# A change to a kernel

A Trainium2 kernel in raw Bass. Each change is traced through the code before it is run; then its result is given, and at the end why.

## The inputs

From the reference program:

~~~python
kernel_name = 'mk_lm_tower_d1_tok_ids2048_r4_417db0'
~~~

The reference program's inputs, by name, type and shape:

~~~text
x: int32 [32, 128]
L0_tok_weight: float32 [32000, 512]
L0_tok_lora_A: float32 [16, 32000]
L0_tok_lora_B: float32 [512, 16]
L0_tok_magnitude: float32 [512]
L0_attn_w_q: float32 [512, 512]
L0_attn_w_k: float32 [512, 512]
L0_attn_w_v: float32 [512, 512]
L0_attn_w_o: float32 [512, 512]
L0_ffn_Wr: float32 [8, 512]
L0_ffn_Wg: float32 [8, 352, 512]
L0_ffn_Wu: float32 [8, 352, 512]
L0_ffn_Wd: float32 [8, 512, 352]
L0_ffn_Wsg: float32 [704, 512]
L0_ffn_Wsu: float32 [704, 512]
L0_ffn_Wsd: float32 [512, 704]
~~~

## The kernel

This version passes the check below. Parts that the changes do not touch are left out, as marked.

~~~python
from contextlib import ExitStack
import concourse.bass as bass
from concourse import mybir
F32 = mybir.dt.float32
F32R = mybir.dt.float32r
BF16 = mybir.dt.bfloat16
I32 = mybir.dt.int32
U32 = mybir.dt.uint32
ALU = mybir.AluOpType
ACT = mybir.ActivationFunctionType
X_AXIS = mybir.AxisListType.X
P = 128
SEQS, T = 32, 128
D = 512
KT = D // P
HEADS, DH = 16, 32
# ... lines 17 to 20 left out
EXPERTS, TOP = 8, 2
# ... lines 22 to 27 left out
HALF = CHUNK // 2
SEQ_GROUP = 4
assert CHUNKS == SEQS
def after(eng, semaphore, value):
    if not isinstance(value, int) or value > 0:
        eng.wait_ge(semaphore, value)
# ... lines 34 to 41 left out
def embed(nc, ids, table, table_c, lora_a, lora_a_t, lora_b_t, magnitude_t, attn_ws, H, rows_i, h_in, wT, w_scale, S_bc, ident, ones):
    with ExitStack() as ctx:
# ... lines 44 to 47 left out
        def sem(name):
            return ctx.enter_context(nc.semaphore(name))
# ... lines 50 to 63 left out
        part = sb("part", [P, 2, KT])
        total = sb("total", [P, KT])
        root = sb("root", [P, KT])
        half = sb("half", [P, KT])
# ... lines 68 to 92 left out
        def _(sp):
# ... lines 94 to 121 left out
        def _(pool):
# ... lines 123 to 130 left out
            def gather(i):
                after(pool, gathered[i % SEQ_GROUP], 16 * (i // SEQ_GROUP))
                at = bass.IndirectOffsetOnAxis(ap=rows_i[:, i:i + 1], axis=0)
# ... lines 134 to 154 left out
        def _(act):
# ... lines 156 to 199 left out
        def _(dve):
# ... lines 201 to 246 left out
            def trip(g):
                first = isinstance(g, int) and g == 0
# ... lines 249 to 282 left out
        def _(pe):
# ... lines 284 to 286 left out
            def lora_half(g, half):
# ... lines 288 to 290 left out
                at = slice(half * D // 2, (half + 1) * D // 2)
                for j in range(SEQ_GROUP):
                    mm = pe.matmul(lora_ps[j][:, at], a_group_t[DH * j:DH * (j + 1), :], b_rep[DH * j:DH * (j + 1), at], start=True, stop=True)
                if half:
                    mm.then_inc(lora_done, 1)
            def products(c, g, q):
                pe.wait_ge(a_lo, 4 + c + 1)
                for k in range(KT):
                    pe.wait_ge(added, c * KT + k + 1)
                    for h in range(2):
                        mm = pe.matmul(norm_ps[k % 2][:, h, 0:HALF], b_split[:, k * P:(k + 1) * P],
# ... lines 302 to 326 left out
            for k in range(KT):
                pe.wait_ge(diagonal, k + 1)
                mm = pe.matmul(misc_ps[:, k * P:(k + 1) * P], ones[:, :], diag[:, k, :], start=(k == 0), stop=(k == KT - 1),
# ... lines 330 to 337 left out
def attend(nc, table, packed, w_stage, router_t, x2_dram, x2T_dram, H, rows_i, h_in, wT, w_scale, S_bc, ident, ones, gate_values, gate_experts):
    with ExitStack() as ctx:
# ... lines 340 to 345 left out
        def sem(name):
            return ctx.enter_context(nc.semaphore(name))
# ... lines 348 to 365 left out
        QT = pair("QT", [P, KT, T])
        K_T = pair("K_T", [P, KT, T])
# ... lines 368 to 391 left out
        S = ps("S", [P, GROUPS, 512])
        bank = [ps(f"bank{i}", [P, 512]) for i in range(4)]
# ... lines 394 to 413 left out
        PROBS_BANK = (1, 0, 1, 2)
# ... lines 415 to 425 left out
        def _(sp):
            sp.dma_start(wr[:, :, :], router_t.rearrange("(k p) e -> p k e", p=P)).then_inc(w_in, 16)
            sp.dma_start(w_stage[:, :], packed[EXPERTS]).then_inc(stage_in, 16)
            def body(ahead, norm, fit, proj, score, out, route):
                if route.yes:
                    sp.wait_ge(x2_done, route.next)
                    sp.dma_start(x2_dram[bass.ds(route.i * T, T), :], x2[route.b][:, :]).then_inc(x2_out[route.b], 16)
                    sp.wait_ge(x2T_done, route.next)
                    sp.dma_start(x2T_dram[bass.ds(route.i, 1), :, :].rearrange("s p d -> (s p) d"),
                                 x2T[route.b][:, :, :].rearrange("p k t -> p (k t)")).then_inc(x2T_out[route.b], 16)
# ... lines 436 to 441 left out
        def _(pool):
# ... lines 443 to 447 left out
            def body(ahead, norm, fit, proj, score, out, route):
                if fit.yes:
                    pool.wait_ge(dequant_done, fit.next)
                    after(pool, spread_done, fit.i - 1)
                    pool.tensor_tensor(diag[fit.b][:, :], ident[:, :], dequant[fit.b][:, 0:1].to_broadcast([P, P]), ALU.mult).then_inc(diag_done, 1)
                    pool.wait_ge(diag_done, fit.next)
                if norm.yes:
                    pool.wait_ge(moments_done, norm.next)
                    after(pool, y_done, norm.i)
                    pool.tensor_tensor(rstd[norm.b][:, 0:1], moments[norm.b][:, 1:2], eps[:, :], ALU.add).then_inc(eps_added, 1)
                    pool.wait_ge(eps_added, norm.next)
                    pool.tensor_tensor(rstd[norm.b][:, 1:2], rstd[norm.b][:, 0:1], minus_half[:, :], ALU.pow).then_inc(rstd_done, 1)
                    pool.wait_ge(rstd_done, norm.next)
                if out.yes:
                    pool.wait_ge(moments2_done, out.next)
                    pool.tensor_tensor(rstd2[:, 0:1], moments2[:, 1:2], eps[:, :], ALU.add).then_inc(eps2_added, 1)
                    pool.wait_ge(eps2_added, out.next)
                    after(pool, x2_done, out.i)
                    pool.tensor_tensor(rstd2[:, 1:2], rstd2[:, 0:1], minus_half[:, :], ALU.pow).then_inc(rstd2_done, 1)
                    pool.wait_ge(rstd2_done, out.next)
                if ahead.yes:
                    if out.yes:
                        pool.wait_ge(x2_done, out.next)
                    pool.wait_ge(h_in[ahead.i % EARLY_ROWS], 16 * (ahead.i // EARLY_ROWS + 1))
                    pool.tensor_tensor(row(H, ahead.i), row(H, ahead.i), S_bc[:, :], ALU.mult).then_inc(rows_scaled, 1)
                    pool.wait_ge(rows_scaled, ahead.next)
                    if EARLY_ROWS <= ahead.i + ROWS_AHEAD < SEQS:
                        add_table_row(pool, table, rows_i, h_in, H, ahead.i + ROWS_AHEAD)
# ... lines 476 to 478 left out
        def _(act):
            def body(ahead, norm, fit, proj, score, out, route):
# ... lines 481 to 529 left out
                if fit.yes:
# ... lines 531 to 535 left out
                    act.activation(scale_bc[:, :], bank[3][:, 0:T], ACT.Copy).then_inc(scale_bc_done, 1)
            steps(act, body)
        @block.vector
        def _(dve):
            dve.tensor_scalar(qk_scale[:, :], w_scale[:, 0:1], w_scale[:, 1:2], DH**-0.5, ALU.mult, ALU.mult).then_inc(dve_const, 1)
# ... lines 541 to 547 left out
            def body(ahead, norm, fit, proj, score, out, route):
# ... lines 549 to 552 left out
                if out.yes:
# ... lines 554 to 556 left out
                    dve.tensor_scalar(dequant2[:, :], absmax2[:, :], QUANT_MIN, 1.0 / QMAX, ALU.max, ALU.mult).then_inc(dequant2_done, 1)
# ... lines 558 to 560 left out
                    dve.tensor_scalar(o_scale[:, :], dequant2[:, :], w_scale[:, 3:4], None, ALU.mult).then_inc(o_scaled, 1)
                bc = scale_bc[:, :].unsqueeze(1).to_broadcast([P, KT, T])
                if proj.yes:
                    dve.wait_ge(scale_bc_done, proj.next)
                    dve.wait_ge(q_done, proj.next)
                    dve.scalar_tensor_tensor(out=QT[proj.b][:, :, :], in0=bank[0][:, :].rearrange("p (k t) -> p k t", k=KT), scalar=qk_scale[:, 0:1],
                                             in1=bc, op0=ALU.mult, op1=ALU.mult).then_inc(QT_done, 1)
# ... lines 568 to 570 left out
                if norm.yes:
                    carry(rows_scaled, norm.next)
                    dve.bn_stats(stats[:, :], row(H, norm.i)).then_inc(stats_done, 1)
                if proj.yes:
                    dve.wait_ge(k_done, proj.next)
                    dve.tensor_tensor(K_T[proj.b][:, :, :], bank[2][:, :].rearrange("p (k t) -> p k t", k=KT), bc, ALU.mult).then_inc(K_scaled, 1)
                if route.yes:
                    dve.wait_ge(logits_done, route.next)
                    dve.tensor_reduce(neg_logit[:, :], bank[3][:, 0:EXPERTS], X_AXIS, ALU.max, negate=True).then_inc(neg_logit_done, 1)
# ... lines 580 to 585 left out
                if out.yes:
# ... lines 587 to 589 left out
                    dve.scalar_tensor_tensor(out=row(H, out.i), in0=bank[2][:, :], scalar=o_scale[:, 0:1], in1=row(H, out.i),
                                             op0=ALU.mult, op1=ALU.add).then_inc(residual_done, 1)
                    carry(residual_done, out.next)
                    dve.bn_stats(stats2[:, :], row(H, out.i)).then_inc(stats2_done, 1)
                if norm.yes:
                    dve.wait_ge(rstd_done, norm.next)
                    after(dve, z_done, norm.i - 1)
                    dve.tensor_scalar(y[norm.b][:, :], row(H, norm.i), moments[norm.b][:, 0:1], rstd[norm.b][:, 1:2], ALU.subtract, ALU.mult).then_inc(y_done, 1)
# ... lines 598 to 600 left out
                if norm.yes:
# ... lines 602 to 605 left out
                    dve.tensor_scalar(dequant[norm.b][:, :], absmax[:, :], QUANT_MIN, 1.0 / QMAX, ALU.max, ALU.mult).then_inc(dequant_done, 1)
                    dve.wait_ge(dequant_done, norm.next)
                    dve.reciprocal(quant[norm.b][:, :], dequant[norm.b][:, :]).then_inc(quant_done, 1)
                if fit.yes:
                    dve.wait_ge(dequant_done, fit.next)
                    after(dve, V_done, fit.i - 1)
                    dve.tensor_scalar(v_scale[fit.b][:, :], dequant[fit.b][:, :], w_scale[:, 2:3], None, ALU.mult).then_inc(v_scaled, 1)
                if route.yes:
# ... lines 614 to 616 left out
                    dve.tensor_scalar(gate[:, :], e_logit[:, :], e_inv[:, 0:1], None, ALU.mult).then_inc(gate_done, 1)
# ... lines 618 to 621 left out
                    dve.tensor_scalar(row(gate_values, route.i), top_v[:, 0:TOP], 1.0, None, ALU.mult).then_inc(gates_kept, 1)
                    dve.wait_ge(top_i_done, route.next)
                    dve.tensor_scalar(row(gate_experts, route.i), top_i[:, 0:TOP], 1.0, None, ALU.mult).then_inc(gates_kept, 1)
                if out.yes:
                    dve.wait_ge(rstd2_done, out.next)
                    after(dve, x2_out[out.b], (out.i // 2) * 16 if isinstance(out.i, int) else (out.i - out.b) * 8)
                    dve.tensor_scalar(x2[out.b][:, :], row(H, out.i), moments2[:, 0:1], rstd2[:, 1:2], ALU.subtract, ALU.mult).then_inc(x2_done, 1)
                if score.yes:
# ... lines 630 to 635 left out
                    dve.tensor_tensor(heads, summed[:, :, :, 0:DH], inv_sum[:, :, :].unsqueeze(3).to_broadcast([P, GROUPS, PER_GROUP, DH]),
                                      ALU.mult).then_inc(attn_done, 1)
# ... lines 638 to 640 left out
        def _(pe):
            pe.wait_ge(const_made, 4)
            pe.wait_ge(w_in, 16)
            def turn(to, tile, identity):
                for k in range(KT):
                    mm = pe.transpose(to[:, k * T:(k + 1) * T], tile[:, k * P:(k + 1) * P], identity[:, :])
                return mm
            def body(ahead, norm, fit, proj, score, out, route):
                def turn_probs(j):
                    pe.wait_ge(exp_done, score.i * GROUPS + j + 1)
                    for m in range(PER_GROUP):
                        mm = pe.transpose(bank[PROBS_BANK[j]][:, m * T:(m + 1) * T], prob[:, j, m * T:(m + 1) * T], ident[:, :])
                    mm.then_inc(prob_turned, 1)
                def heads(j):
                    pe.wait_ge(probT_done, score.i * GROUPS + j + 1)
                    for m in range(PER_GROUP):
                        mm = pe.matmul(S[:, j, m * (DH + 1):(m + 1) * (DH + 1)], probT[:, j, m * T:(m + 1) * T],
                                       VX[score.b][:, j * PER_GROUP + m, :], start=True, stop=True)
                    mm.then_inc(heads_done, 1)
                def project(which, to, done):
                    for m in range(KT):
                        for k in range(KT):
                            mm = pe.matmul(bank[to][:, m * T:(m + 1) * T], wT[which][:, k, m * P:(m + 1) * P], xqT[proj.b][:, k, :],
                                           start=(k == 0), stop=(k == KT - 1))
                    mm.then_inc(done, 1)
# ... lines 666 to 668 left out
                if score.yes:
# ... lines 670 to 672 left out
                    for m in range(KT):
                        for j in range(GROUPS):
                            at = slice(DH * j, DH * (j + 1))
                            mm = pe.matmul(S[:, j, m * T:(m + 1) * T], QT[score.b][at, m, :], K_T[score.b][at, m, :], start=True, stop=True)
                            if m == KT - 1:
                                mm.then_inc(scores_done, 1)
                if route.yes:
                    pe.wait_ge(x2_done, route.next)
                    turn(bank[1], x2[route.b], ident).then_inc(x2_turned, 1)
                if out.yes:
# ... lines 683 to 685 left out
                    turn(bank[0], z2, ident).then_inc(aq_turned, 1)
                if proj.yes:
                    project(1, 2, k_done)
                if route.yes:
# ... lines 690 to 693 left out
                    for k in range(KT):
                        mm = pe.matmul(bank[3][:, 0:EXPERTS], x2T[route.b][:, k, :], wr[:, k, :], start=(k == 0), stop=(k == KT - 1))
                    mm.then_inc(logits_done, 1)
                if score.yes:
                    turn_probs(0)
                if out.yes:
# ... lines 700 to 702 left out
                    for k in range(KT):
                        mm = pe.matmul(bank[2][:, :], aqT[:, k, :], wT[3][:, k, :], start=(k == 0), stop=(k == KT - 1))
                    mm.then_inc(projected, 1)
# ... lines 706 to 713 left out
                if fit.yes:
                    pe.wait_ge(z_done, fit.next)
                    turn(bank[0], z[fit.b], ident).then_inc(xq_turned, 1)
# ... lines 717 to 732 left out
                if fit.yes:
                    pe.wait_ge(xqT_done, fit.next)
                    pe.wait_ge(scale_bc_done, fit.next)
                    for k in range(KT):
                        mm = pe.matmul(bank[3][:, :], xqT[fit.b][:, k, :], wT[2][:, k, :], start=(k == 0), stop=(k == KT - 1))
                    mm.then_inc(v_done, 1)
            steps(pe, body)
ROUTED_F = 352
F_TILES = ((0, 128), (128, 128), (256, 96))
WIDE, NARROW = 64, 32
UP_ORDER = ((0, 128), (128, 128), (256, WIDE), (256 + WIDE, NARROW))
UP_COLS = KT * 2 * ROUTED_F
DOWN_COLS = len(F_TILES) * D
PACKED = UP_COLS + DOWN_COLS
LO_STEPS = (2, 2, 1)
PIECES = ((0, UP_COLS // 2), (UP_COLS // 2, UP_COLS), (UP_COLS, PACKED))
BLOCK = 2 * P
TOKENS = SEQS * T
SHARED_BLOCKS = TOKENS // BLOCK
FULL_BLOCKS = TOP * TOKENS // BLOCK
HALF_BLOCKS = EXPERTS - 1
ROUTED_BLOCKS = FULL_BLOCKS + HALF_BLOCKS
SLOT_TILES = 2 * FULL_BLOCKS + HALF_BLOCKS
def experts(nc, packed, w_stage, x2_dram, x2T_dram, slot_token, y_dram, out, H, ident, ones, gate_values, gate_experts):
    with ExitStack() as ctx:
# ... lines 758 to 761 left out
        def sem(name):
            return ctx.enter_context(nc.semaphore(name))
        w_split = [sb(f"w_split{i}", [P, 2 * PACKED], F32R) for i in range(2)]
        K_COLS, BOTH_FROM, BOTH_TO = 4 * ROUTED_F, 2 * ROUTED_F - 2 * NARROW, 2 * ROUTED_F + 2 * NARROW
        up_all = [w[:, 0:2 * UP_COLS].rearrange("p (k c) -> p k c", k=KT) for w in w_split]
        up_hi = [u[:, :, 0:2 * ROUTED_F] for u in up_all]
        up_narrow = [u[:, :, BOTH_FROM:BOTH_TO] for u in up_all]
        up_lo = [u[:, :, BOTH_TO:K_COLS] for u in up_all]
# ... lines 770 to 777 left out
        xT_hi = [sb(f"xT_hi{i}", [P, KT, BLOCK], F32R) for i in range(2)]
        xT_lo = [sb(f"xT_lo{i}", [P, KT, BLOCK], F32R) for i in range(2)]
        act_g = sb("act_g", [P, 3, BLOCK])
        h = sb("h", [P, 3, BLOCK])
        h_hi = [sb(f"h_hi{i}", [P, 3, BLOCK], F32R) for i in range(2)]
        h_lo = [sb(f"h_lo{i}", [P, 3, BLOCK], F32R) for i in range(2)]
# ... lines 784 to 789 left out
        block_expert = sb("block_expert", [P, ROUTED_BLOCKS], I32)
# ... lines 791 to 794 left out
        E, SE = EXPERTS, EXPERTS * SEQS
# ... lines 796 to 798 left out
        before = early(comb[1], 0, E, SEQS)
# ... lines 800 to 802 left out
        block_no = early(y, 0, ROUTED_BLOCKS, E)
        slot_f = early(y, 512, 1, TOP * SEQS)
        tile_f = early(y, 576, 1, TOP * SEQS)
        block_f = early(y, 640, 1, ROUTED_BLOCKS)
        count = early(y, 700, 1, E)
        count_i = early(y, 708, 1, E, I32)
        past_odd = early(y, 320, HALF_BLOCKS, E)
        odd_no = early(y, 384, 1, HALF_BLOCKS)
# ... lines 811 to 814 left out
        nothing = early(y, 896, 1, SLOT_TILES, I32)
        below = sb("below", [P, P])
        xT_ps = ps("xT_ps", [P, KT, BLOCK])
        up_ps = [ps(f"up_ps{j}", [P, 512]) for j in range(3)]
        down_ps = [ps(f"down_ps{j}", [P, 512]) for j in range(2)]
        route_ps = ps("route_ps", [P, 512])
        made, masked, plan, counted, blocks_known = sem("made"), sem("masked"), sem("plan"), sem("counted"), sem("blocks_known")
        table_zeroed, scattered, table_in = sem("table_zeroed"), sem("scattered"), sem("table_in")
        stage_in = [sem(f"stage_in{i}") for i in range(3)]
        w_hi_done = [sem(f"w_hi_done{i}") for i in range(3)]
        w_lo_done = [sem(f"w_lo_done{i}") for i in range(3)]
        rows_in = [sem(f"rows_in{i}") for i in range(2)]
# ... lines 827 to 843 stand in the diff
            return 1 if kind == "H" else 2
        def split(tile, kind):
            return tile[:, :, 0:tiles(kind) * P].rearrange("p k (r t) -> p k r t", r=tiles(kind))
        def turned(odd, kind):
            return split(xT_ps, kind) if kind in ("B", "H") else xr[odd][:, :, :].rearrange("p r (k t) -> p k r t", k=KT)
        def w_buffer(odd, kind):
            return (odd + 1) % 2 if kind in ("B", "H") else 0
        def each_block(eng, body, after_first=None, after_second=None, after_fourth=None):
            body(0, 0, "A", None, "A")
            if after_first:
                after_first()
            body(1, 1, "A", "A", "A")
            if after_second:
                after_second()
            body(2, 0, "A", "A", "A")
            body(3, 1, "A", "A", "A")
            if after_fourth:
                after_fourth()
            with eng.Fori(0, (B_FROM - 6) // 2) as m:
                for u in range(2):
# ... lines 864 to 881 stand in the diff
            body(N - 1, 0, "C", "C", None)
        @block.sync
        def _(sp):
            def load_weights(w, expert):
                for piece, (a, b) in enumerate(PIECES):
                    after(sp, w_lo_done[piece], w * LO_STEPS[piece])
                    sp.dma_start(w_stage[:, a:b], packed[bass.ds(expert, 1), :, a:b].rearrange("e p c -> (e p) c")).then_inc(stage_in[piece], 16)
            def load_rows(n, odd, first):
# ... lines 890 to 902 stand in the diff
            sp.dma_start(slot_token.rearrange("(p c) x -> p (c x)", p=P), nothing[:, 0, :]).then_inc(table_zeroed, 16)
            load_rows(2, 0, 0)
            load_rows(3, 1, 0)
            sp.wait_ge(blocks_known, 1)
            block_weights(0)
            with sp.Fori(0, (SHARED_BLOCKS - 4) // 2) as m:
                for u in range(2):
# ... lines 910 to 919 stand in the diff
            load_weights(LAST_W, EXPERTS + 1)
            store_rows(ROUTED_BLOCKS - 3)
            load_rows(C_FROM + 1, 1 - C_FROM % 2, C_FROM)
            store_rows(ROUTED_BLOCKS - 2)
            store_rows(ROUTED_BLOCKS - 1)
            with sp.Fori(0, (SHARED_BLOCKS - 2) // 2) as m:
                for u in range(2):
                    load_rows(m * 2 + (C_FROM + 2 + u), u % 2 ^ (C_FROM % 2), C_FROM)
            def store_out(i):
                sp.wait_ge(combined, (i + 1) * TOP)
                sp.dma_start(out[bass.ds(i, 1), :, :].rearrange("s p d -> (s p) d"), row(H, i)).then_inc(out_stored, 16)
            with sp.Fori(0, SEQS) as i:
                store_out(i)
            sp.wait_ge(out_stored, 16 * SEQS)
            sp.wait_ge(y_stored, 16 * ROUTED_BLOCKS)
        @block.gpsimd
        def _(pool):
            pool.iota(expert_no, pattern=[[1, E], [0, SEQS]], base=0, channel_multiplier=0, allow_small_or_imprecise_dtypes=True).then_inc(made, 1)
            pool.iota(block_no[:, 0:FULL_BLOCKS, :], pattern=[[2, FULL_BLOCKS], [0, E]], base=0, channel_multiplier=0,
                      allow_small_or_imprecise_dtypes=True).then_inc(made, 1)
            pool.iota(block_no[:, FULL_BLOCKS:, :], pattern=[[1, HALF_BLOCKS], [0, E]], base=2 * FULL_BLOCKS, channel_multiplier=0,
# ... lines 941 to 949 left out
            pool.wait_ge(plan, 1)
            for t in range(TOP):
                for i in range(SEQS):
                    pool.indirect_dma_start(out=slot_token, out_offset=bass.IndirectOffsetOnAxis(ap=table_i[:, t * SEQS + i:t * SEQS + i + 1], axis=0),
                                            in_=token_i[:, i:i + 1], in_offset=None).then_inc(scattered, 16)
            pool.wait_ge(scattered, 16 * TOP * SEQS)
            pool.dma_start(slot_tokens[:, :], slot_token.rearrange("(p c) x -> p (c x)", p=P)).then_inc(table_in, 16)
            pool.wait_ge(table_in, 16)
            for r in range(ROUTED_BLOCKS):
                n = B_FROM + r
                if r < 2:
# ... lines 961 to 968 stand in the diff
            for i in range(SEQS):
                after(pool, combined, (i - 1) * TOP)
                for t in range(TOP):
                    pool.indirect_dma_start(out=comb[i % 2][:, t, :], out_offset=None, in_=y_dram,
                                            in_offset=bass.IndirectOffsetOnAxis(ap=slot_i[:, t * SEQS + i:t * SEQS + i + 1], axis=0)).then_inc(comb_in[i % 2], 16)
        @block.scalar
        def _(act):
            def turned_hi(n, odd, kind):
                if kind in ("B", "H"):
                    act.wait_ge(x_turned, n - B_FROM + 1)
                elif kind == "A":
                    act.wait_ge(rows_in[odd], (n - odd) * 8 + 16)
                else:
                    act.wait_ge(rows_in[odd], (n - C_FROM - (1 - odd)) * 8 + 16 + B_FROM * 8)
                after(act, up_done, (n - 1) * 3)
                act.activation(split(xT_hi[odd], kind), turned(odd, kind), ACT.Copy).then_inc(xT_hi_done, 1)
            def weights_hi(w, piece, buffer):
                after(act, stage_in[piece], w * 16)
                act.activation(hi_part(piece, buffer), staged(piece), ACT.Copy).then_inc(w_hi_done[piece], 1)
            def take_y(n, kind):
                if kind == "B":
# ... lines 990 to 1018 stand in the diff
                    weights_hi(w, 2, buffer)
            weights_hi(0, 0, 0)
            weights_hi(0, 1, 0)
            turned_hi(0, 0, "A")
            weights_hi(0, 2, 0)
            each_block(act, body)
        @block.vector
        def _(dve):
            def turned_lo(n, odd, kind):
                dve.wait_ge(xT_hi_done, n + 1)
                after(dve, up_done, (n - 1) * 3)
                dve.tensor_tensor(split(xT_lo[odd], kind), turned(odd, kind), split(xT_hi[odd], kind).bitcast(F32), ALU.subtract).then_inc(xT_lo_done, 1)
            def weights_lo(w, piece, buffer):
                dve.wait_ge(w_hi_done[piece], w + 1)
                whole, hi = staged(piece), hi_part(piece, buffer).bitcast(F32)
                if piece == 2:
                    dve.tensor_tensor(down_lo[buffer], whole, hi, ALU.subtract).then_inc(w_lo_done[piece], 1)
                else:
                    k = slice(2 * piece, 2 * piece + 2)
                    dve.tensor_tensor(up_lo[buffer][:, k, :], whole[:, :, 0:BOTH_FROM], hi[:, :, 0:BOTH_FROM], ALU.subtract).then_inc(w_lo_done[piece], 1)
                    dve.tensor_tensor(up_narrow[buffer][:, k, 2 * NARROW:4 * NARROW], whole[:, :, BOTH_FROM:2 * ROUTED_F],
                                      hi[:, :, BOTH_FROM:2 * ROUTED_F], ALU.subtract).then_inc(w_lo_done[piece], 1)
# ... lines 1041 to 1066 left out
            def plan_experts():
# ... lines 1068 to 1080 left out
                dve.tensor_copy(block_expert[:, :], block_f[:, 0, :]).then_inc(blocks_known, 1)
            def plan_slots():
# ... lines 1083 to 1101 left out
                for t in range(TOP):
                    did(dve.tensor_tensor(hot[t], hot[t], upto, ALU.mult))
                    did(dve.tensor_reduce(slot_f[:, 0, t * SEQS:(t + 1) * SEQS], hot[t].rearrange("p e s -> p s e"), X_AXIS, ALU.add))
# ... lines 1105 to 1107 left out
                did(dve.tensor_scalar(tile_f[:, 0, :], tile_f[:, 0, :], float(1 - P * SLOT_TILES), None, ALU.mult))
                did(dve.scalar_tensor_tensor(out=tile_f[:, 0, :], in0=slot_f[:, 0, :], scalar=float(SLOT_TILES), in1=tile_f[:, 0, :],
                                             op0=ALU.mult, op1=ALU.add))
                dve.tensor_copy(table_i[:, :], tile_f[:, 0, :]).then_inc(plan, 1)
            def take_y(n, kind):
                if kind in ("B", "H"):
                    dve.wait_ge(down_done, n * 2 + 1)
                    after(dve, y_stored, (n - B_FROM) * 16)
                    dve.tensor_copy(y[:, 0, :], down_ps[0][:, :]).then_inc(y_taken, 3 - tiles(kind))
                elif kind:
                    first = 0 if kind == "A" else C_FROM
                    for r in range(2):
                        i = (n - first) * 2 + r
                        dve.wait_ge(down_done, n * 2 + r + 1)
                        dve.tensor_tensor(row(H, i), row(H, i), down_ps[r][:, :], ALU.add).then_inc(y_taken, 1)
            def combine(i, odd):
                dve.wait_ge(comb_in[odd], (i - odd) * TOP * 8 + TOP * 16)
                for t in range(TOP):
                    if t:
# ... lines 1127 to 1159 stand in the diff
                if kind == "C" and kind_before == "C":
                    dve.wait_ge(y_taken, n * 2)
                    if not isinstance(n, int) or n > C_FROM + 1:
                        for r in range(2):
                            combine((n - (C_FROM + 1)) * 2 + r, r)
            weights_lo(0, 0, 0)
            weights_lo(0, 1, 0)
            turned_lo(0, 0, "A")
            weights_lo(0, 2, 0)
            plan_choices()
            each_block(dve, body, plan_blocks, plan_experts, plan_slots)
            take_y(N - 1, "C")
            dve.wait_ge(y_taken, 2 * N)
            for i in range(SEQS - 2, SEQS):
                combine(i, i % 2)
        @block.tensor
        def _(pe):
            def count_choices():
                pe.wait_ge(masked, 2)
                pe.wait_ge(counted, 3)
                flat = chosen.rearrange("p e s -> p (e s)")
                pe.matmul(route_ps[:, 0:SE], below[:, :], flat, start=True, stop=True)
                pe.matmul(route_ps[:, SE:2 * SE], ones[:, :], flat, start=True, stop=True).then_inc(masked, 1)
            def three(out, a_hi, a_lo, b_hi, b_lo, first, last):
# ... lines 1184 to 1216 stand in the diff
                for r in range(tiles(kind)):
                    after(pe, y_taken, n * 2)
                    for j, (_, f) in enumerate(F_TILES):
                        c = j * D
                        mm = three(down_ps[r][:, :], h_hi[odd][0:f, j, r * P:(r + 1) * P], h_lo[odd][0:f, j, r * P:(r + 1) * P],
                                   down_hi[buffer][0:f, c:c + D], down_lo[buffer][0:f, c:c + D], j == 0, j == 2)
                    mm.then_inc(down_done, 3 - tiles(kind))
# ... lines 1224 to 1237 stand in the diff
                        mm = pe.transpose(xT_ps[:, k, r * P:(r + 1) * P], xr[odd][:, r, k * P:(k + 1) * P], ident[:, :])
                mm.then_inc(x_turned, 1)
            each_block(pe, body, count_choices)
            down(N - 1, 0, "C", LAST_W, 0)
def tower(nc, a, out):
    x2_dram = nc.dram_tensor("x2_rows", [TOKENS, D], F32, kind="Internal").ap()
    x2T_dram = nc.dram_tensor("x2_turned", [SEQS, P, D], F32, kind="Internal").ap()
    y_dram = nc.dram_tensor("slot_rows", [SLOT_TILES * P, D], F32, kind="Internal").ap()
    slot_token = nc.dram_tensor("slot_token", [SLOT_TILES * P, 1], I32, kind="Internal").ap()
    with ExitStack() as ctx:
        def sb(name, shape, dt=F32):
            return ctx.enter_context(nc.sbuf_tensor(name, shape, dt))
        H = sb("H", [P, SEQS, D])
        ident, ones = sb("ident", [P, P]), sb("ones", [P, P])
        gate_values, gate_experts = sb("gate_values", [P, SEQS, TOP]), sb("gate_experts", [P, SEQS, TOP])
        w_stage = sb("w_stage", [P, PACKED])
        with ExitStack() as attention:
            wT = [attention.enter_context(nc.sbuf_tensor(f"wT_{n}", [P, KT, D], BF16)) for n in "qkvo"]
            w_scale = attention.enter_context(nc.sbuf_tensor("w_scale", [P, 4], F32))
            S_bc = attention.enter_context(nc.sbuf_tensor("S_bc", [P, D], F32))
            rows_i = attention.enter_context(nc.sbuf_tensor("rows_i", [P, SEQS], I32))
# ... lines 1259 to 1263 left out
def kernel(x, L0_tok_weight, L0_tok_lora_A, L0_tok_lora_B, L0_tok_magnitude, L0_attn_w_q, L0_attn_w_k, L0_attn_w_v, L0_attn_w_o,
# ... lines 1265 to 1279 left out
    both = packed[:, :, :UP_COLS].reshape(n, P, KT, 2 * ROUTED_F)
    for start, f in UP_ORDER:
        for half, w in enumerate((gates, ups)):
            at = 2 * start + half * f
# ... lines 1284 to 1305 left out
~~~

## The check

Each version is built for the chip and then run in the instruction-level simulator with its race detector on. The run must end, and the outputs must be finite and agree with the reference within bounds. A version can fail by a data race, a semaphore race, a deadlock, NaN or inf, wrong values, a read of memory that it has not written, or a refusal by the build. The simulator fills memory that was never written with NaN and refuses most reads of bytes that still belong to an earlier tile.

## Change 1, to the kernel above

~~~diff
--- before.py
+++ after.py
@@ -827,17 +827,30 @@
         rows_gathered = [sem(f"rows_gathered{i}") for i in range(2)]
         x_turned, xT_hi_done, xT_lo_done = sem("x_turned"), sem("xT_hi_done"), sem("xT_lo_done")
         up_done, silu_done, h_done, h_hi_done, h_lo_done = sem("up_done"), sem("silu_done"), sem("h_done"), sem("h_hi_done"), sem("h_lo_done")
-        tail_added = sem("tail_added")
+        tail_added, h_turned = sem("tail_added"), sem("h_turned")
+        both_half = up_ps[0][:, :].rearrange("p (a g f) -> p a g f", a=2, g=2)
+        gate_half, up_half = both_half[:, :, 0, :], both_half[:, :, 1, :]
+        tail_half = 2 * WIDE + 2 * NARROW
+        def turns_before(n):
+            return ROUTED[:n - B_FROM].count("H")
         down_done, y_taken, y_stored = sem("down_done"), sem("y_taken"), sem("y_stored")
         comb_in = [sem(f"comb_in{i}") for i in range(2)]
         combined, out_stored = sem("combined"), sem("out_stored")
         block = ctx.enter_context(nc.Block())
         B_FROM = SHARED_BLOCKS
-        H_FROM = B_FROM + FULL_BLOCKS
         C_FROM = B_FROM + ROUTED_BLOCKS
         N = C_FROM + SHARED_BLOCKS
         LAST_W = ROUTED_BLOCKS + 1
-        assert (C_FROM - B_FROM) % 2 == 1 and B_FROM % 2 == 0 and FULL_BLOCKS % 2 == 0
+        ROUTED = ("BBBBH" * HALF_BLOCKS + "B" * (FULL_BLOCKS - 4 * HALF_BLOCKS))
+        assert len(ROUTED) == ROUTED_BLOCKS and ROUTED.count("B") == FULL_BLOCKS
+        def plan_no(r):
+            return ROUTED[:r].count("B") if ROUTED[r] == "B" else FULL_BLOCKS + ROUTED[:r].count("H")
+        def first_tile(r):
+            no = plan_no(r)
+            return 2 * no if ROUTED[r] == "B" else FULL_BLOCKS + no
+        def kind_of(n):
+            return "A" if n < B_FROM else ROUTED[n - B_FROM] if n < C_FROM else "C"
+        assert (C_FROM - B_FROM) % 2 == 1 and B_FROM % 2 == 0
         def w_of(n, kind):
             return 0 if kind == "A" else LAST_W if kind == "C" else n - (B_FROM - 1)
         def tiles(kind):
@@ -864,18 +877,8 @@
                     body(m * 2 + (4 + u), u, "A", "A", "A")
             body(B_FROM - 2, 0, "A", "A", "A")
             body(B_FROM - 1, 1, "A", "A", "B")
-            body(B_FROM, 0, "B", "A", "B")
-            body(B_FROM + 1, 1, "B", "B", "B")
-            with eng.Fori(0, (FULL_BLOCKS - 4) // 2) as m:
-                for u in range(2):
-                    body(m * 2 + (B_FROM + 2 + u), u, "B", "B", "B")
-            body(H_FROM - 2, 0, "B", "B", "B")
-            body(H_FROM - 1, 1, "B", "B", "H")
-            body(H_FROM, 0, "H", "B", "H")
-            for n in range(H_FROM + 1, C_FROM - 1):
-                body(n, n % 2, "H", "H", "H")
-            body(C_FROM - 1, 0, "H", "H", "C")
-            body(C_FROM, 1, "C", "H", "C")
+            for n in range(B_FROM, C_FROM + 1):
+                body(n, n % 2, kind_of(n), kind_of(n - 1), kind_of(n + 1))
             with eng.Fori(0, (SHARED_BLOCKS - 2) // 2) as m:
                 for u in range(2):
                     body(m * 2 + (C_FROM + 1 + u), u % 2, "C", "C", "C")
@@ -890,13 +893,11 @@
                 after(sp, xT_lo_done, n - 1)
                 sp.dma_start(xr[odd][:, :, :], x2T_dram[bass.ds((n - first) * 2, 2), :, :].rearrange("s p d -> p s d")).then_inc(rows_in[odd], 16)
             def block_weights(r):
-                load_weights(r + 1, sp.value_load(block_expert[0:1, bass.ds(r, 1)], min_val=0, max_val=EXPERTS - 1))
+                load_weights(r + 1, sp.value_load(block_expert[0:1, bass.ds(plan_no(r), 1)], min_val=0, max_val=EXPERTS - 1))
             def store_rows(r):
                 sp.wait_ge(y_taken, (r + B_FROM + 1) * 2)
-                if isinstance(r, int) and r >= FULL_BLOCKS:
-                    sp.dma_start(y_dram[bass.ds((r + FULL_BLOCKS) * P, P), :], y[:, 0, :]).then_inc(y_stored, 16)
-                else:
-                    sp.dma_start(y_dram[bass.ds(r * BLOCK, BLOCK), :].rearrange("(a p) d -> p a d", p=P), y[:, :, :]).then_inc(y_stored, 16)
+                count = tiles(ROUTED[r])
+                sp.dma_start(y_dram[bass.ds(first_tile(r) * P, count * P), :].rearrange("(a p) d -> p a d", p=P), y[:, 0:count, :]).then_inc(y_stored, 16)
             load_rows(0, 0, 0)
             load_rows(1, 1, 0)
             sp.wait_ge(made, 6)
@@ -910,10 +911,7 @@
                     load_rows(m * 2 + (4 + u), u, 0)
             for r in range(1, 3):
                 block_weights(r)
-            with sp.Fori(0, FULL_BLOCKS) as r:
-                block_weights(r + 3)
-                store_rows(r)
-            for r in range(FULL_BLOCKS, ROUTED_BLOCKS - 3):
+            for r in range(ROUTED_BLOCKS - 3):
                 block_weights(r + 3)
                 store_rows(r)
             load_rows(C_FROM, C_FROM % 2, C_FROM)
@@ -961,8 +959,8 @@
                     pool.wait_ge(xT_lo_done, n - 1)
                 else:
                     pool.wait_ge(x_turned, r - 1)
-                for a in range(2 if r < FULL_BLOCKS else 1):
-                    tile = 2 * min(r, FULL_BLOCKS) + max(r - FULL_BLOCKS, 0) + a
+                for a in range(tiles(ROUTED[r])):
+                    tile = first_tile(r) + a
                     pool.indirect_dma_start(out=xr[n % 2][:, a, :], out_offset=None, in_=x2_dram,
                                             in_offset=bass.IndirectOffsetOnAxis(ap=slot_tokens[:, tile:tile + 1], axis=0)).then_inc(rows_gathered[n % 2], 16)
             pool.wait_ge(y_stored, 16 * ROUTED_BLOCKS)
@@ -990,29 +988,47 @@
                     act.wait_ge(down_done, n * 2 + 2)
                     after(act, y_stored, (n - B_FROM) * 16)
                     act.activation(y[:, 1, :], down_ps[1][:, :], ACT.Copy).then_inc(y_taken, 1)
+            def silu_full(n, odd):
+                for j, (_, f) in enumerate(F_TILES):
+                    act.wait_ge(up_done, n * 3 + j + 1)
+                    after(act, h_done, (n - 1) * 4 + j + 1 + j // 2)
+                    wide = WIDE if j == 2 else f
+                    act.activation(act_g[0:wide, j, :], up_ps[j][0:wide, 0:BLOCK], ACT.Silu).then_inc(silu_done, 1)
+                    if j == 2:
+                        act.activation(act_g[WIDE:P, j, :], up_ps[j][WIDE:P, BLOCK:2 * BLOCK], ACT.Copy).then_inc(silu_done, 1)
+                        act.wait_ge(tail_added, n * 2 + 1)
+                        act.activation(act_g[WIDE:f, j, :], act_g[WIDE:f, j, :], ACT.Silu).then_inc(silu_done, 1)
+                    act.wait_ge(h_done, n * 4 + j + 1 + j // 2)
+                    after(act, down_done, (n - 1) * 2)
+                    act.activation(h_hi[odd][0:f, j, :], h[0:f, j, :], ACT.Copy).then_inc(h_hi_done, 1)
+            def silu_half(n):
+                act.wait_ge(up_done, n * 3 + 1)
+                after(act, h_done, n * 4)
+                act.activation(act_g[:, 0, :].rearrange("p (a f) -> p a f", a=2), gate_half, ACT.Silu).then_inc(silu_done, 1)
+                act.wait_ge(up_done, n * 3 + 3)
+                act.activation(act_g[:, 1, 0:WIDE], up_ps[1][:, 0:WIDE], ACT.Silu).then_inc(silu_done, 1)
+                act.activation(act_g[:, 1, WIDE:WIDE + NARROW], up_ps[1][:, 2 * WIDE:2 * WIDE + NARROW], ACT.Silu).then_inc(silu_done, 3)
+            def turned_h_hi(n, odd):
+                act.wait_ge(h_turned, turns_before(n) + 1)
+                after(act, down_done, (n - 1) * 2)
+                act.activation(h_hi[odd][:, 0:2, 0:P], up_ps[2][:, 0:2 * P].rearrange("p (j t) -> p j t", j=2), ACT.Copy).then_inc(h_hi_done, 2)
+                act.activation(h_hi[odd][0:96, 2, 0:P], up_ps[2][0:96, 2 * P:3 * P], ACT.Copy).then_inc(h_hi_done, 1)
             def body(n, odd, kind, kind_before, kind_after):
                 if kind_after:
                     turned_hi(n + 1, 1 - odd, kind_after)
-                new = kind_after in ("B", "H") or (kind, kind_after) == ("H", "C")
+                if kind_before == "H":
+                    turned_h_hi(n - 1, 1 - odd)
+                new = kind_after in ("B", "H") or (kind, kind_after) == ("B", "C")
                 w = w_of(n + 1, kind_after) if new else None
                 buffer = w_buffer(1 - odd, kind_after) if new else None
                 if new:
                     act.wait_ge(up_done, n * 3)
                     weights_hi(w, 0, buffer)
                     weights_hi(w, 1, buffer)
-                cols = tiles(kind) * P
-                for j, (_, f) in enumerate(F_TILES):
-                    act.wait_ge(up_done, n * 3 + j + 1)
-                    after(act, h_done, (n - 1) * 4 + j + 1 + j // 2)
-                    wide = WIDE if j == 2 else f
-                    act.activation(act_g[0:wide, j, 0:cols], up_ps[j][0:wide, 0:cols], ACT.Silu).then_inc(silu_done, 1)
-                    if j == 2:
-                        act.activation(act_g[WIDE:P, j, 0:cols], up_ps[j][WIDE:P, BLOCK:BLOCK + cols], ACT.Copy).then_inc(silu_done, 1)
-                        act.wait_ge(tail_added, n * 2 + 1)
-                        act.activation(act_g[WIDE:f, j, 0:cols], act_g[WIDE:f, j, 0:cols], ACT.Silu).then_inc(silu_done, 1)
-                    act.wait_ge(h_done, n * 4 + j + 1 + j // 2)
-                    after(act, down_done, (n - 1) * 2)
-                    act.activation(h_hi[odd][0:f, j, 0:cols], h[0:f, j, 0:cols], ACT.Copy).then_inc(h_hi_done, 1)
+                if kind == "H":
+                    silu_half(n)
+                else:
+                    silu_full(n, odd)
                 take_y(n - 1, kind_before)
                 if new:
                     act.wait_ge(down_done, n * 2)
@@ -1127,33 +1143,54 @@
                         dve.wait_ge(combined, i * TOP + t)
                     dve.scalar_tensor_tensor(out=row(H, i), in0=comb[odd][:, t, :], scalar=gate_values[:, bass.ds(i, 1), t],
                                              in1=row(H, i), op0=ALU.mult, op1=ALU.add).then_inc(combined, 1)
+            def gate_full(n, odd):
+                for j, (_, f) in enumerate(F_TILES):
+                    dve.wait_ge(silu_done, n * 5 + j + 1 + j // 2)
+                    after(dve, h_lo_done, (n - 1) * 3 + j + 1)
+                    if j < 2:
+                        dve.tensor_tensor(h[0:f, j, :], act_g[0:f, j, :], up_ps[j][0:f, BLOCK:2 * BLOCK], ALU.mult).then_inc(h_done, 1)
+                    else:
+                        after(dve, h_done, (n - 1) * 4 + 4)
+                        dve.tensor_tensor(act_g[WIDE:f, j, :], act_g[WIDE:f, j, :], up_ps[j][0:NARROW, BLOCK:2 * BLOCK],
+                                          ALU.add).then_inc(tail_added, 1)
+                        dve.tensor_tensor(h[WIDE:f, j, :], act_g[f:P, j, :], up_ps[j][NARROW:2 * NARROW, BLOCK:2 * BLOCK],
+                                          ALU.add).then_inc(tail_added, 1)
+                        dve.tensor_tensor(h[0:WIDE, j, :], act_g[0:WIDE, j, :], up_ps[j][WIDE:P, 0:BLOCK], ALU.mult).then_inc(h_done, 1)
+                        dve.wait_ge(silu_done, n * 5 + 5)
+                        dve.wait_ge(tail_added, n * 2 + 2)
+                        dve.tensor_tensor(h[WIDE:f, j, :], act_g[WIDE:f, j, :], h[WIDE:f, j, :], ALU.mult).then_inc(h_done, 1)
+                    dve.wait_ge(h_hi_done, n * 3 + j + 1)
+                    dve.tensor_tensor(h_lo[odd][0:f, j, :], h[0:f, j, :], h_hi[odd][0:f, j, :].bitcast(F32), ALU.subtract).then_inc(h_lo_done, 1)
+            def gate_half_rows(n):
+                rows = h[:, :, :].rearrange("p j t -> p (j t)")
+                dve.wait_ge(silu_done, n * 5 + 1)
+                dve.tensor_tensor(rows[:, 0:2 * P].rearrange("p (a f) -> p a f", a=2), act_g[:, 0, :].rearrange("p (a f) -> p a f", a=2), up_half,
+                                  ALU.mult).then_inc(h_done, 1)
+                dve.wait_ge(silu_done, n * 5 + 5)
+                dve.tensor_tensor(rows[:, 2 * P:2 * P + WIDE], act_g[:, 1, 0:WIDE], up_ps[1][:, WIDE:2 * WIDE], ALU.mult).then_inc(tail_added, 2)
+                dve.tensor_tensor(rows[:, 2 * P + WIDE:ROUTED_F], act_g[:, 1, WIDE:WIDE + NARROW], up_ps[1][:, 2 * WIDE + NARROW:2 * WIDE + 2 * NARROW],
+                                  ALU.mult).then_inc(h_done, 3)
+            def turned_h_lo(n, odd):
+                for count, at, rows in ((2, 0, P), (3, 2, 96)):
+                    dve.wait_ge(h_hi_done, n * 3 + count)
+                    turned_h = up_ps[2][0:rows, at * P:count * P].rearrange("p (j t) -> p j t", j=count - at)
+                    dve.tensor_tensor(h_lo[odd][0:rows, at:count, 0:P], turned_h, h_hi[odd][0:rows, at:count, 0:P].bitcast(F32),
+                                      ALU.subtract).then_inc(h_lo_done, count - at)
             def body(n, odd, kind, kind_before, kind_after):
                 if kind_after:
                     turned_lo(n + 1, 1 - odd, kind_after)
-                new = kind_after in ("B", "H") or (kind, kind_after) == ("H", "C")
+                if kind_before == "H":
+                    turned_h_lo(n - 1, 1 - odd)
+                new = kind_after in ("B", "H") or (kind, kind_after) == ("B", "C")
                 w = w_of(n + 1, kind_after) if new else None
                 buffer = w_buffer(1 - odd, kind_after) if new else None
                 if new:
                     weights_lo(w, 0, buffer)
                     weights_lo(w, 1, buffer)
-                cols = tiles(kind) * P
-                for j, (_, f) in enumerate(F_TILES):
-                    dve.wait_ge(silu_done, n * 5 + j + 1 + j // 2)
-                    after(dve, h_lo_done, (n - 1) * 3 + j + 1)
-                    if j < 2:
-                        dve.tensor_tensor(h[0:f, j, 0:cols], act_g[0:f, j, 0:cols], up_ps[j][0:f, BLOCK:BLOCK + cols], ALU.mult).then_inc(h_done, 1)
-                    else:
-                        after(dve, h_done, (n - 1) * 4 + 4)
-                        dve.tensor_tensor(act_g[WIDE:f, j, 0:cols], act_g[WIDE:f, j, 0:cols], up_ps[j][0:NARROW, BLOCK:BLOCK + cols],
-                                          ALU.add).then_inc(tail_added, 1)
-                        dve.tensor_tensor(h[WIDE:f, j, 0:cols], act_g[f:P, j, 0:cols], up_ps[j][NARROW:2 * NARROW, BLOCK:BLOCK + cols],
-                                          ALU.add).then_inc(tail_added, 1)
-                        dve.tensor_tensor(h[0:WIDE, j, 0:cols], act_g[0:WIDE, j, 0:cols], up_ps[j][WIDE:P, 0:cols], ALU.mult).then_inc(h_done, 1)
-                        dve.wait_ge(silu_done, n * 5 + 5)
-                        dve.wait_ge(tail_added, n * 2 + 2)
-                        dve.tensor_tensor(h[WIDE:f, j, 0:cols], act_g[WIDE:f, j, 0:cols], h[WIDE:f, j, 0:cols], ALU.mult).then_inc(h_done, 1)
-                    dve.wait_ge(h_hi_done, n * 3 + j + 1)
-                    dve.tensor_tensor(h_lo[odd][0:f, j, 0:cols], h[0:f, j, 0:cols], h_hi[odd][0:f, j, 0:cols].bitcast(F32), ALU.subtract).then_inc(h_lo_done, 1)
+                if kind == "H":
+                    gate_half_rows(n)
+                else:
+                    gate_full(n, odd)
                 take_y(n - 1, kind_before)
                 if new:
                     weights_lo(w, 2, buffer)
@@ -1184,33 +1221,57 @@
                 pe.matmul(out, a_hi, b_hi, start=first, stop=False)
                 pe.matmul(out, a_hi, b_lo, start=False, stop=False)
                 return pe.matmul(out, a_lo, b_hi, start=False, stop=last)
-            def up(n, odd, kind, w, buffer):
-                cols = tiles(kind) * P
+            def up_full(n, odd, kind_before, w, buffer):
                 pe.wait_ge(xT_lo_done, n + 1)
                 for piece in range(2):
                     pe.wait_ge(w_lo_done[piece], (w + 1) * LO_STEPS[piece])
                 def part(out, at, f, k, first, last):
                     hi, lo = up_hi[buffer][:, k, at:at + f], up_lo[buffer][:, k, at:at + f]
-                    return three(out, hi, lo, xT_hi[odd][:, k, 0:cols], xT_lo[odd][:, k, 0:cols], first, last)
+                    return three(out, hi, lo, xT_hi[odd][:, k, :], xT_lo[odd][:, k, :], first, last)
                 for j in range(2):
                     after(pe, h_done, (n - 1) * 4 + j + 1)
                     for half in range(2):
                         for k in range(KT):
-                            mm = part(up_ps[j][:, half * BLOCK:half * BLOCK + cols], j * 2 * P + half * P, P, k, k == 0, k == KT - 1)
+                            mm = part(up_ps[j][:, half * BLOCK:(half + 1) * BLOCK], j * 2 * P + half * P, P, k, k == 0, k == KT - 1)
                     mm.then_inc(up_done, 1)
                 after(pe, h_done, (n - 1) * 4 + 3)
+                if kind_before == "H":
+                    pe.wait_ge(h_lo_done, n * 3)
                 wide_at = 2 * 2 * P
                 for k in range(KT):
-                    part(up_ps[2][:, 0:cols], wide_at, 2 * WIDE, k, k == 0, k == KT - 1)
+                    part(up_ps[2][:, 0:BLOCK], wide_at, 2 * WIDE, k, k == 0, k == KT - 1)
                 for k in range(KT):
                     if k:
-                        pe.matmul(up_ps[2][0:2 * NARROW, BLOCK:BLOCK + cols], up_narrow[buffer][:, k - 1, 0:2 * NARROW], xT_lo[odd][:, k - 1, 0:cols],
+                        pe.matmul(up_ps[2][0:2 * NARROW, BLOCK:2 * BLOCK], up_narrow[buffer][:, k - 1, 0:2 * NARROW], xT_lo[odd][:, k - 1, :],
                                   start=False, stop=False)
                     if k == KT - 1:
-                        pe.matmul(up_ps[2][0:2 * NARROW, BLOCK:BLOCK + cols], up_narrow[buffer][:, k, 0:2 * NARROW], xT_lo[odd][:, k, 0:cols],
+                        pe.matmul(up_ps[2][0:2 * NARROW, BLOCK:2 * BLOCK], up_narrow[buffer][:, k, 0:2 * NARROW], xT_lo[odd][:, k, :],
                                   start=False, stop=False)
-                    mm = pe.matmul(up_ps[2][:, BLOCK:BLOCK + cols], up_narrow[buffer][:, k, :], xT_hi[odd][:, k, 0:cols], start=(k == 0), stop=(k == KT - 1))
+                    mm = pe.matmul(up_ps[2][:, BLOCK:2 * BLOCK], up_narrow[buffer][:, k, :], xT_hi[odd][:, k, :], start=(k == 0), stop=(k == KT - 1))
                 mm.then_inc(up_done, 1)
+            def up_half_block(n, odd, w, buffer):
+                pe.wait_ge(xT_lo_done, n + 1)
+                for piece in range(2):
+                    pe.wait_ge(w_lo_done[piece], (w + 1) * LO_STEPS[piece])
+                pe.wait_ge(h_done, (n - 1) * 4 + 2)
+                tail = tail_half + 4 * P
+                for k in range(KT):
+                    x_hi, x_lo, w_all = xT_hi[odd][:, k, 0:P], xT_lo[odd][:, k, 0:P], up_all[buffer][:, k, :]
+                    pe.matmul(up_ps[0][:, :], x_hi, w_all[:, 0:4 * P], start=(k == 0), stop=False)
+                    pe.matmul(up_ps[1][:, 0:tail_half], x_hi, w_all[:, 4 * P:tail], start=(k == 0), stop=False)
+                    pe.matmul(up_ps[0][:, :], x_hi, up_lo[buffer][:, k, 0:4 * P], start=False, stop=False)
+                    pe.matmul(up_ps[1][:, 0:2 * WIDE], x_hi, up_lo[buffer][:, k, 4 * P:BOTH_FROM], start=False, stop=False)
+                    pe.matmul(up_ps[1][:, 2 * WIDE:tail_half], x_hi, up_narrow[buffer][:, k, 2 * NARROW:4 * NARROW], start=False, stop=False)
+                    wide = pe.matmul(up_ps[0][:, :], x_lo, w_all[:, 0:4 * P], start=False, stop=(k == KT - 1))
+                    last = pe.matmul(up_ps[1][:, 0:tail_half], x_lo, w_all[:, 4 * P:tail], start=False, stop=(k == KT - 1))
+                wide.then_inc(up_done, 1)
+                last.then_inc(up_done, 2)
+            def turn_h(n):
+                pe.wait_ge(h_done, n * 4 + 4)
+                rows = h[:, :, :].rearrange("p j t -> p (j t)")
+                for j, (start, f) in enumerate(F_TILES):
+                    mm = pe.transpose(up_ps[2][0:f, j * P:(j + 1) * P], rows[:, start:start + f], ident[:, :])
+                mm.then_inc(h_turned, 1)
             def down(n, odd, kind, w, buffer):
                 pe.wait_ge(h_lo_done, n * 3 + 3)
                 pe.wait_ge(w_lo_done[2], w + 1)
@@ -1224,14 +1285,16 @@
             def body(n, odd, kind, kind_before, kind_after):
                 if kind_after in ("B", "H"):
                     turn(n + 1, 1 - odd, kind_after)
-                up(n, odd, kind, w_of(n, kind), w_buffer(odd, kind))
+                if kind_before == "H":
+                    turn_h(n - 1)
+                if kind == "H":
+                    up_half_block(n, odd, w_of(n, kind), w_buffer(odd, kind))
+                else:
+                    up_full(n, odd, kind_before, w_of(n, kind), w_buffer(odd, kind))
                 if kind_before:
                     down(n - 1, 1 - odd, kind_before, w_of(n - 1, kind_before), w_buffer(1 - odd, kind_before))
             def turn(n, odd, kind):
-                if kind == "H":
-                    pe.wait_ge(rows_gathered[odd], FULL_BLOCKS * 16 + ((n - H_FROM) // 2 + 1) * 16)
-                else:
-                    pe.wait_ge(rows_gathered[odd], (n - B_FROM - odd) * 16 + 32)
+                pe.wait_ge(rows_gathered[odd], 16 * sum(tiles(ROUTED[r]) for r in range(odd, n - B_FROM + 1, 2)))
                 after(pe, xT_lo_done, n)
                 for r in range(tiles(kind)):
                     for k in range(KT):
~~~

### Trace

1. Hunks in order.
- Setup: new `h_turned`; views `gate_half`, `up_half` of `up_ps[0]`; `tail_half` = 192; `ROUTED` = "BBBBH"×7 + "BBBB"; `plan_no`, `first_tile`, `kind_of`.
- `each_block`: blocks 16..55 unrolled by `kind_of`.
- SP: `block_weights` indexes by `plan_no`; `store_rows` by `first_tile`; loop unrolled.
- Pool: gather tile by `first_tile`.
- ACT: `silu_full`, `silu_half`, `turned_h_hi`; `new` now ("B","C").
- DVE: `gate_full`, `gate_half_rows`, `turned_h_lo`.
- PE: `up_full`, `up_half_block`, `turn_h` (writes `up_ps[2]`), new `rows_gathered` count.

2. Numbers. FULL_BLOCKS 32, HALF_BLOCKS 7, B_FROM 16, C_FROM 55. H blocks are r = 4, 9, …, 34, so n = 20, 25, …, 50. r = 38 (n = 54) is B, so ("B","C") loads weight 40 in body 54. Each H lies between two B blocks.

3. Indices. r=4: `plan_no` 32, `first_tile` 64. r=5: plan 4, tile 8. r=34: plan 38, tile 70 < SLOT_TILES 71. r=38: plan 31, tiles 62, 63. Every slot tile is gathered and stored once, with the expert of the same plan number.

4. `rows_gathered`. Pool increments `rows_gathered[n % 2]` by 16 per tile, and n%2 = r%2. n=16: 32. n=20, odd 0: r = 0, 2, 4 give 2+2+1 tiles, 80. n=21: r = 1, 3, 5, 96. Pool's `x_turned >= r - 1` holds the next gather into that slot until the turn is done, so the sums are exact.

5. Counts per H block: `up_done` 1+2 = 3, `silu_done` 1+1+3 = 5, `h_done` 1+3 = 4, `tail_added` 2, `h_hi_done` 2+1 = 3, `h_lo_done` 2+1 = 3. They equal the full-block rates. One producer engine per semaphore, so jumps over a waited value are unambiguous.

6. Deadlock around n=20? PE body 21: turn(22), `turn_h(20)` needs `h_done` 84 (DVE body 20), then `up_full(21)`; j=2 needs `h_lo_done` 63. ACT body 21: `turned_hi(22)` needs `x_turned` 7 and `up_done` 63, both issued earlier; `turned_h_hi(20)` needs `h_turned` 1 and `down_done` 38. DVE body 21: `turned_lo(22)`, then `turned_h_lo(20)` reaches 63. `up_full(21)` needs weight 6, split in body 20. No cycle.

7. SP registers. With the unrolled loop SP now issues 39 `value_load`s against 8 traced before. Their release is inside the builder, and the Trainium skill does not say; this remains a build risk that the printed lines do not decide.

8. Values in `up_half_block`. Columns 0:512 of `w_all` are gate0, up0, gate1, up1, matching `(a g f)`. Columns 512:704 are wide gate 64, wide up 64, narrow gate 32, narrow up 32. `up_lo` 512:640 and `up_narrow` 64:128 supply the lo parts. `silu_half` reads 0:64 and 128:160; DVE reads 64:128 and 160:192. One `start` per bank, two banks, so no group clears another. `rows` 0:352 is then features in F_TILES order. `turn_h` writes three non-accumulating fp32 transposes; all bytes read by `turned_h_hi` (0:256 on 128 partitions, 256:384 on 96) are written. Operands are legal: one PSUM input per DVE instruction, N ≤ 512.

9. PSUM ordering into the H block. `up_half_block(20)` waits `h_done >= 78`, DVE's j=1 product of block 19, after the silus on banks 0 and 1. Closed. Out of it: `turn_h` waits 84, which precedes `up_full(21)` on PE; the TensorE page states matmuls complete in program order. ACT and DVE on bank 1 are split by `silu_done >= n*5+5`.

10. Bank `up_ps[2]` after the turn. ACT issues two copies: columns 0:256 (`h_hi_done` to 62), then columns 256:384 on partitions 0:96 (to 63). DVE's first pass `(2, 0, P)` waits only `h_hi_done >= n*3+2` = 62 and reads `up_ps[2][0:128, 0:256]`. ACT's second copy reads the same bank, quadrants 0–2, with nothing ordering it against this DVE read. The Trainium skill, "PSUM — Partial Sum Buffer", states that ScalarE-read with VectorE-read on one bank × quadrant collides even at disjoint columns. This is an unordered bank pair at every H block, first at n=20 in body 21.

11. `h` overwritten in `gate_half_rows(20)`. The old loop had `after(dve, h_lo_done, (n-1)*3+j+1)` before each write of `h`; the new function has only `silu_done >= 101` before the first product and `silu_done >= 105` before the others. The first product writes `rows[:, 0:256]` = `h[:, 0, :]`. Its readers in block 19: ACT's `h_hi` copy j=0 (`h_hi_done` 58, which DVE waited on: ordered) and DVE's own `h_lo` subtract j=0 (`h_lo_done` 58). Does any chain carry 58? `silu_done` 101 comes from ACT after `h_done >= 80`; DVE's increments to 78, 79, 80 follow the j=0 and j=1 subtracts in its queue. Whether a later instruction's completion covers the earlier read depends on DVE completion order; the PSUM page calls the queue strict FIFO, which is issue order. No wait names `h_lo_done` 58 or 59. The writes touch only `h[:,0,:]` and `h[:,1,0:96]`, so this write-after-read is covered at best by implication; a weaker suspicion, met in body 20.

12. `act_g` in `silu_half(20)`: `after(act, h_done, 80)` covers all DVE reads of block 19. Back: `silu_full(21)` j=0 waits `h_done >= 81`, the first H product reading `act_g[:,0]`; j=1 waits 82, reached only by the jump to 84, and `up_done` 65 comes via `turn_h`'s wait on 84 too. Closed.

13. `h` in `gate_full(21)`: writes follow `h_lo_done >= 61`, which follows `h_hi_done` 62 and `h_turned`, so PE's transposes have read `h`. `turn_h` waits 84 from the third product; the second product signals only `tail_added`, so PE's read of `rows[:, 256:320]` rests on DVE completion order, with no wait of its own.

14. `up_ps[2]` written by `turn_h(20)`: block 19's readers finished by `h_done` 80 < 84. `up_full(21)` j=2 waits `h_lo_done >= 63`, after both ACT copies. `h_hi[0]` and `h_lo[0]` overwritten after `down_done >= 38`, down(18), the last reader of that buffer. Closed.

15. `y` and stores: unchanged waits by r; H writes `y[:,0]` with `y_taken` +2 and stores `count` = 1 tile. `y_stored` gains 16 per block in r order, each copy gated by the previous store.

16. Weighing. Values, counts and liveness hold. The certain structural fault is step 10: two engines reading bank `up_ps[2]` in shared quadrants with no semaphore between ACT's second copy and DVE's first subtract. Steps 11 and 13 add same-memory pairs ordered only by queue implication. The register question of step 7 would come earlier but is not shown by the code. The forecast is a data race at the first H block.

Verdict before the run: it fails with a data race (chance of passing: 36 in 100).

### Result

The version failed with a data race.

~~~text
PsumBankConflict: PSUM bank conflict (core 0): DVE READ(up_ps2) and the earlier Activation READ(up_ps2) both use PSUM bank 4, partitions 0-31, and nothing orders them: the earlier instruction is Activation instruction #1286 and engine DVE is only synchronized with Activation instructions through #1285.
Prior Instruction I-8210 : ACT Activation out=[dt.float32r@h_hi0_set+512:[[768, 96], [1, 128]]] in=[dt.float32@up_ps2_set+256:[[512, 96], [1, 128]], 0, 1, 0] func=ActivationFunctionType.Copy  update:S[h_hi_done]++1
Current Instruction I-10103 : DVE TensorTensor out=[dt.float32r@h_lo0_set:[[768, 128], [256, 2], [1, 128]]] in=[dt.float32@up_ps2_set:[[512, 128], [1, 256]], dt.float32@h_hi0_set:[[768, 128], [256, 2], [1, 128]]] op=AluOpType.subtract  update:S[h_lo_done]+=2
~~~

## Trying a fix

Step 10 found this fault. ACT #1286 is the second copy of `turned_h_hi`, reading `up_ps2` from offset 256. DVE's first subtract was synchronized only through #1285, the copy behind `n * 3 + 2`. Its wait must also cover the second copy's increment.

~~~diff
--- before.py
+++ after.py
@@ -1173,5 +1173,5 @@
             def turned_h_lo(n, odd):
                 for count, at, rows in ((2, 0, P), (3, 2, 96)):
-                    dve.wait_ge(h_hi_done, n * 3 + count)
+                    dve.wait_ge(h_hi_done, n * 3 + 3)
                     turned_h = up_ps[2][0:rows, at * P:count * P].rearrange("p (j t) -> p j t", j=count - at)
                     dve.tensor_tensor(h_lo[odd][0:rows, at:count, 0:P], turned_h, h_hi[odd][0:rows, at:count, 0:P].bitcast(F32),
~~~

At n = 20 both subtracts now wait for `h_hi_done` 63, so both ACT reads of the bank precede either DVE read. ACT's copies need only `h_turned` and an earlier `down_done`, so no cycle arises, and all increments keep their sizes. PE still enters the bank only after `h_lo_done` 63. The remaining risk is a fault hidden behind the first, chiefly the pairs of steps 11 and 13, which the order of DVE's queue and the wait on `h_done` should cover. Chance of passing: 84 in 100.

The patched version passed the check.

The pass confirms that the wait for both copies closes the reported pair; the patched version was not run on a chip. It cures the fault: DVE's first subtract gives up its overlap with ACT's second copy, and the change otherwise stands. The second pass's wait now adds nothing. The forecast's "PE still enters the bank only after `h_lo_done` 63" holds for `up_full(21)`; `turn_h(20)` itself enters it earlier, on `h_done` 84.

## Why change 1 failed

The Trainium skill, "PSUM — Partial Sum Buffer", puts the limit at bank × quadrant, so disjoint columns do not help. Before the change `h_hi` and `h_lo` were made from `h` in SBUF, so this split put no two engines on one PSUM bank. On a chip, where the reads overlap, that page reports status 1004 and wrong read data.

The trace in hindsight. One detail of step 11 is false: DVE's increment of `h_done` to 78 is the j=1 product, which comes before the j=1 subtract in `gate_full`; 79 and 80 follow both subtracts. ACT waits for 80, so the step's conclusion stands. Step 10 decided the case. Step 7 rested on unseen builder behaviour; the result settles it, since the build succeeded. Steps 11 and 13 raised the missing `h_lo_done` wait in `gate_half_rows` and the turn's read of `rows[:, 256:320]` without a wait of its own; the patched version keeps both unchanged and the check accepted them, which settles nothing about the chip. Step 3's match of slot tiles to experts rests on left-out planning lines; the patched version's agreement with the reference supports it.

To carry over. When a change splits an evacuation of one PSUM bank into several ScalarE and VectorE reads, check that every ScalarE access and every VectorE access to the same bank and quadrant are ordered one way or the other, even where they touch different columns.
